# A change to a kernel

A Trainium2 kernel in Tile. Each change is traced through the code before it is run; then its result is given, and at the end why.

## The inputs

From the reference program:

~~~python
kernel_name = 'mk_conv_seq_d2_conv_nchw128_9ff37a'
~~~

The reference program's inputs, by name, type and shape:

~~~text
x: float32 [16, 128, 56, 56]
L0_conv_pos_w: float32 [128, 1, 3, 3]
L0_conv_pos_b: float32 [128]
L0_conv_ln1_g: float32 [128]
L0_conv_ln1_b: float32 [128]
L0_conv_qkv_w: float32 [128, 384]
L0_conv_qkv_b: float32 [384]
L0_conv_lepe_w: float32 [128, 1, 5, 5]
L0_conv_lepe_b: float32 [128]
L0_conv_wo_w: float32 [128, 128]
L0_conv_wo_b: float32 [128]
L0_conv_ln2_g: float32 [128]
L0_conv_ln2_b: float32 [128]
L0_conv_mlp_w1: float32 [128, 384]
L0_conv_mlp_b1: float32 [384]
L0_conv_mlp_w2: float32 [384, 128]
L0_conv_mlp_b2: float32 [128]
L1_conv_conv_w: float32 [128, 128, 3, 3]
L1_conv_conv_b: float32 [128]
L1_conv_gn_w: float32 [128]
L1_conv_gn_b: float32 [128]
L1_conv_in_proj_w: float32 [64, 16]
L1_conv_conv1d_w: float32 [32, 1, 4]
L1_conv_conv1d_b: float32 [32]
L1_conv_x_proj_w: float32 [33, 32]
L1_conv_dt_proj_w: float32 [32, 1]
L1_conv_dt_proj_b: float32 [32]
L1_conv_A_log: float32 [32, 16]
L1_conv_D: float32 [32]
L1_conv_out_proj_w: float32 [16, 32]
~~~

## The kernel

This version passes the check below. Parts that the changes do not touch are left out, as marked.

~~~python
from contextlib import ExitStack
from functools import partial
import numpy as np
import concourse.bass as bass
import concourse.tile as tile
from concourse import mybir
from concourse._compat import with_exitstack
F32 = mybir.dt.float32
U32 = mybir.dt.uint32
AF = mybir.ActivationFunctionType
ALU = mybir.AluOpType
AX = mybir.AxisListType
PSUM = bass.MemoryType.PSUM
P = 128
H = W = 56
HW = H * W
WIN = 7
NW = WIN * WIN
WP = 64
BLK = 448
NBLK = HW // BLK
HEADS = 4
HD = 32
TOPK = 4
HID = 384
SCALE = P ** -0.5
LN_EPS = 1e-6
GN_EPS = 1e-5
EXP_LN = "natural_log_exp_and_others"
SILU = "silu_and_others"
_PERM = np.concatenate([np.arange(0, P, 2), np.arange(1, P, 2)])
def _vectors(cols):
    return np.ascontiguousarray(np.stack(cols, axis=1))
# ... lines 34 to 47 left out
def _layer0_constants():
    mean = np.full((P, P), 1.0 / P, np.float32)
    return {"k_ident": np.eye(P, dtype=np.float32), "k_mean": mean, "k_centre": np.eye(P, dtype=np.float32) - mean}
_J, _L4, _D8 = np.arange(P) // 32, np.arange(P) // 8 % 4, np.arange(P) % 8
_D = 8 * _J + _D8
def _layer1_arrays(w):
# ... lines 54 to 68 left out
    xp = w["x_proj_w"]
    same = _L4[:, None] == _L4[None, :]
    wv = np.where(same, xp[0][_D][:, None], np.float32(0))
    wbc = np.zeros((P, 2, 4, 16), np.float32)
    alog = np.zeros((P, 4, 16, 8), np.float32)
# ... lines 74 to 94 left out
def _layer1_constants():
    group = _PERM // 32
    gmask = (group[:, None] == group[None, :]).astype(np.float32) / 32.0
    amask = np.zeros((P, 4, 16, 8), np.float32)
    sel = np.zeros((16, 8, 4, 4, 8), np.float32)
# ... lines 100 to 114 left out
def _load(nc, pool, ap, name):
    t = pool.tile(list(ap.shape), F32, tag=name, name=name)
    nc.sync.dma_start(t, ap)
    return t
def _act_set(tc, name):
    tc.keep_in_program_order(tc.nc.scalar.preload_act_table_set(name))
def _chain(tc, start):
    last = {}
    for i in tc.nc.cur_bb.bb.instructions[start:]:
        before = last.get(i.engine)
        if before is not None:
            tc.add_manual_dep(
                i, before, mybir.DependencyInfo(mybir.DependencyClass.NoSync, mybir.DependencyReason.DATA),
                reason="program order",
            )
        last[i.engine] = i.name
class Convolution:
    def __init__(self, nc, pool, t, x1):
        self.nc, self.t, self.x1, self.tails = nc, t, x1, {}
        self.pad = pool.tile([P, H + 2, W + 2], F32, tag="pad", name="pad")
        self.second = pool.tile([P, H + 2, W + 2], F32, tag="y", name="y")
        self.y = self.second.rearrange("c h w -> c (h w)")
        self.weights = pool.tile([P, 9, P], F32, tag="conv", name="conv")
        self.vec = pool.tile(list(t["b_vec"].shape), F32, tag="vec1", name="vec1")
        self.tails[0] = pool.tile([P, 64], F32, tag="tail0", name="tail_0")
    def bring(self):
        self.nc.sync.dma_start(self.weights, self.t["b_conv"])
        self.nc.sync.dma_start(self.vec, self.t["b_vec"])
    def load(self, b):
        self.nc.sync.dma_start(self.pad[:, 1 : H + 1, 1 : W + 1], self.x1[b].rearrange("c (h w) -> c h w", w=W))
    def taps(self, bank, i, taps):
        for k in taps:
            dy, dx = divmod(k, 3)
            self.nc.tensor.matmul(
                bank[:, 0:BLK], lhsT=self.weights[:, k, :],
                rhs=self.pad[:, 8 * i + dy : 8 * i + dy + 8, dx : dx + W], start=(k == 0), stop=(k == 8),
            )
    def keep(self, bank, b, i):
        y, tail, at, bias = self.y, self.tails[b], i * BLK, self.vec[:, 0:1]
        def put(dst, rows, src):
            self.nc.scalar.activation(dst[rows], bank[rows, src], AF.Identity, bias=bias[rows])
        lo, hi = slice(0, 64), slice(64, P)
        if i == NBLK - 1:
            put(y[:, at : HW - 64], lo, slice(0, BLK - 64))
            put(tail, lo, slice(BLK - 64, BLK))
        else:
            put(y[:, at : at + BLK], lo, slice(0, BLK))
        if i == 0:
            put(tail, hi, slice(0, 64))
            put(y[:, 0 : BLK - 64], hi, slice(64, BLK))
        else:
            put(y[:, at - 64 : at + BLK - 64], hi, slice(0, BLK))
@with_exitstack
def layer0(ctx: ExitStack, tc: tile.TileContext, x, t, x1, conv):
    nc = tc.nc
    NB = x.shape[0]
    AHEAD = 5
    OPS = [("begin", 0)] + [(kind, k) for k in range(1, 8) for kind in ("product", "sum")]
    xv = x.rearrange("b (c two) h w -> b two c h w", two=2)
    cst = ctx.enter_context(tc.tile_pool(name="l0c", bufs=1))
    w1 = ctx.enter_context(tc.tile_pool(name="l0w1", bufs=1))
    w2 = ctx.enter_context(tc.tile_pool(name="l0w2", bufs=2))
    w3 = ctx.enter_context(tc.tile_pool(name="l0w3", bufs=3))
    w6 = ctx.enter_context(tc.tile_pool(name="l0w6", bufs=AHEAD + 1))
    banks = ctx.enter_context(tc.tile_pool(name="l0p", bufs=1, space=PSUM))
    pads = (conv.pad, conv.second)
    for pad in pads:
        for edge in (pad[:, 0, :], pad[:, H + 1, :], pad[:, :, 0], pad[:, :, W + 1]):
            nc.gpsimd.memset(edge, 0.0)
    pos = _load(nc, cst, t["a_pos"], "pos")
    ident = _load(nc, cst, t["k_ident"], "ident0")
    for rows in (slice(0, 27), slice(27, H)):
        for two in range(2):
            nc.sync.dma_start(
                pads[0][64 * two : 64 * two + 64, 1 + rows.start : 1 + rows.stop, 1 : W + 1], xv[0, two][:, rows]
            )
    lep = _load(nc, cst, t["a_lepe"], "lep")
    vec = _load(nc, cst, t["a_vec"], "vec0")
    mean = _load(nc, cst, t["k_mean"], "mean")
    centre = _load(nc, cst, t["k_centre"], "centre")
    wqkv = _load(nc, cst, t["a_qkv"], "wqkv")
    wm1 = _load(nc, cst, t["a_w1"], "wm1")
    wo = _load(nc, cst, t["a_wo"], "wo0")
    wm2 = _load(nc, cst, t["a_w2"], "wm2")
    pos_b, ln1_g, ln1_b, lepe_b, wo_b, ln2_g, ln2_b, mlp_b2 = (vec[:, i : i + 1] for i in range(8))
    def bank(name):
        return banks.tile([P, 512], F32, tag=name, name=name)
    g0, ptt, pvt, po, *sums_ = (bank(k) for k in ("g0", "ptt", "pvt", "po", "lepe0", "lepe1"))
    ps = banks.tile([P, 2, 512], F32, tag="ps", name="ps")
    nc.vector.tensor_scalar_add(pos[:, 4:5], pos[:, 4:5], 1.0)
    diag = conv.weights
    for k in range(9):
        nc.vector.tensor_scalar_mul(diag[:, k, :], ident, pos[:, k : k + 1])
    eps = cst.tile([P, 1], F32, tag="eps0", name="eps0")
    nc.vector.memset(eps, LN_EPS)
    zero = cst.tile([P, 1], F32, tag="zero0", name="zero0")
    nc.vector.memset(zero, 0.0)
    vpads = [cst.tile([P, 12, W + 4], F32, tag=f"vpad{k}", name=f"vpad{k}") for k in range(3)]
    for v in vpads:
        nc.gpsimd.memset(v, 0.0)
    images = [{"b": b, "xh": {}, "y2": {}, "q": {}} for b in range(NB)]
    held = {}
    def load(b, two):
        nc.sync.dma_start(pads[b % 2][64 * two : 64 * two + 64, 1 : H + 1, 1 : W + 1], xv[b, two])
    def tap(im, i, k):
        dy, dx = divmod(k, 3)
        return pads[im["b"] % 2][:, 8 * i + dy : 8 * i + dy + 8, dx : dx + W]
    def fresh(im, i):
        pool = w3 if i in (0, 1, 2, NBLK - 1) else w2
        im["xh"][i] = pool.tile([P, BLK], F32, tag=f"xh{i}", name=f"xh_{im['b']}_{i}")
    def spread_taps(im, i, at, taps):
        if taps[0] == 0:
            fresh(im, i)
        for k in taps:
            nc.tensor.matmul(
                at[:, 0:BLK], lhsT=diag[:, k, :], rhs=tap(im, i, k), start=(k == 0), stop=(k == 8),
                skip_group_check=True,
            )
        if taps[-1] == 8:
            nc.scalar.activation(im["xh"][i], at[:, 0:BLK], AF.Identity, bias=pos_b)
    def begin(im, i, engine):
        fresh(im, i)
        out = im["xh"][i].rearrange("c (h w) -> c h w", w=W)
        engine.tensor_scalar(out, tap(im, i, 0), pos[:, 0:1], pos_b, ALU.mult, ALU.add)
    def position(im, i, taps):
        out = im["xh"][i].rearrange("c (h w) -> c h w", w=W)
        for k in taps:
            nc.vector.scalar_tensor_tensor(out, tap(im, i, k), pos[:, k : k + 1], out, ALU.mult, ALU.add)
    def beside(im, i, op):
        kind, k = OPS[op]
        if kind == "begin":
            begin(im, i, nc.gpsimd)
        elif kind == "product":
            held["tap"] = w1.tile([P, BLK], F32, tag="tap", name=f"tap_{im['b']}_{i}_{k}")
            out = held["tap"].rearrange("c (h w) -> c h w", w=W)
            nc.gpsimd.tensor_scalar(out, tap(im, i, k), pos[:, k : k + 1], zero, ALU.mult, ALU.add)
        else:
            nc.gpsimd.tensor_add(im["xh"][i], im["xh"][i], held["tap"])
    def centred(at, im, i):
        held["pc"] = at[:, 0:BLK]
        nc.tensor.matmul(held["pc"], lhsT=centre, rhs=im["xh"][i], start=True, stop=True)
    def squared(n):
        sq = held["sq"] = w1.tile([P, BLK], F32, tag="sq", name=f"sq_{n}")
        nc.scalar.activation(sq, held["pc"], AF.Square)
    def variance(at):
        held["pv"] = at[:, 0:BLK]
        nc.tensor.matmul(held["pv"], lhsT=mean, rhs=held["sq"], start=True, stop=True)
    def deviation(n):
        rstd = held["rstd"] = w1.tile([P, BLK], F32, tag="rstd", name=f"rstd_{n}")
        nc.scalar.activation(rstd, held["pv"], AF.Ln, bias=eps)
        nc.scalar.activation(rstd, rstd, AF.Exp, scale=-0.5)
    by_row = "c (r w x) -> c w r x"
    def windows(im, i):
        n = f"{im['b']}_{i}"
        y = held["y"] = w1.tile([P, BLK], F32, tag="y1", name=f"y1_{n}")
        nc.vector.tensor_mul(
            y.rearrange("c (w r x) -> c w r x", w=WIN, r=8),
            held["pc"].rearrange(by_row, r=8, w=WIN),
            held["rstd"].rearrange(by_row, r=8, w=WIN),
        )
        if i == 0:
            im["sum"] = w2.tile([P, NW], F32, tag="ysum", name=f"ysum_{n}")
            im["kv"] = w2.tile([P, NW, WP, 2], F32, tag="kv", name=f"kv_{n}")
        nc.vector.tensor_reduce(
            im["sum"][:, WIN * i : WIN * i + WIN], y.rearrange("c (w p) -> c w p", p=WP), AX.X, ALU.add
        )
    def project(at, s):
        held["pq", s] = at[:, 0:BLK]
        nc.tensor.matmul(at[:, 0:BLK], lhsT=wqkv[:, s, :], rhs=held["y"], start=True, stop=True)
    def keep(im, i, s):
        src = held["pq", s].rearrange("c (w p) -> c w p", p=WP)
        if s == 0:
            q = im["q"][i] = w1.tile([P, WIN, WP], F32, tag=f"q{i}", name=f"q_{im['b']}_{i}")
            nc.scalar.activation(q, src, AF.Identity, bias=bias[:, 0:1], scale=SCALE)
        else:
            kv = im["kv"][:, WIN * i : WIN * i + WIN, :, s - 1]
            nc.scalar.activation(kv, src, AF.Identity, bias=bias[:, s : s + 1])
    def sums(im):
        b = im["b"]
        for s in range(2):
            nc.tensor.matmul(g0[:, 64 * s : 64 * s + NW], lhsT=wqkv[:, s, :], rhs=im["sum"], start=True, stop=True)
        qs = held["qs"] = w1.tile([P, 2, NW], F32, tag="qs", name=f"qs_{b}")
        for s, scale in ((0, SCALE), (1, 1.0)):
            nc.scalar.activation(
                qs[:, s, :], g0[:, 64 * s : 64 * s + NW], AF.Identity, bias=bias64[:, s : s + 1], scale=scale
            )
    def route(im):
        b, qs = im["b"], held["qs"]
        out = g0[0:NW, 128 : 128 + NW]
        nc.tensor.matmul(out, lhsT=qs[:, 0, :], rhs=qs[:, 1, :], start=True, stop=True)
        logits = w1.tile([NW, NW], F32, tag="logits", name=f"logits_{b}")
        nc.vector.tensor_copy(logits, out)
        top = w1.tile([NW, 8], F32, tag="top", name=f"top_{b}")
        ix = im["ix"] = w2.tile([NW, 8], U32, tag="ix", name=f"ix_{b}")
        nc.vector.max(top, logits)
        nc.vector.max_index(ix, top, logits)
        nc.vector.tensor_scalar_min(ix, ix, NW - 1)
        line = im["line"] = w1.tile([1, NW, TOPK], U32, tag="line", name=f"line_{b}")
        nc.sync.dma_start(line, ix[:, 0:TOPK])
    def gather(im, w):
        sel = im["sel", w] = w6.tile([P, TOPK, WP, 2], F32, tag="sel", name=f"sel_{im['b']}_{w}")
        if w % 2 == 0:
            n = min(2, NW - w)
            _, im["at"] = nc.values_load_multi_w_load_instructions(
                im["line"][:, w : w + n, :].rearrange("o w j -> o (w j)"), engines=(mybir.EngineType.SP,),
                min_val=0, max_val=NW - 1, skip_runtime_bounds_check_because="the indices are at most 48",
            )
        vs = im["at"][TOPK * (w % 2) :]
        for j in range(TOPK):
            nc.sync.dma_start(
                sel[:, j, :, :].rearrange("c p s -> c (p s)"),
                im["kv"][:, bass.ds(vs[j], 1), :, :].rearrange("c o p s -> c (o p s)"),
            )
    def scores(im, w):
        q, sel = im["q"][w // WIN][:, w % WIN, :], im["sel", w]
        for h in range(HEADS):
            p, s = divmod(h, 2)
            rows = slice(HD * h, HD * h + HD)
            nc.tensor.matmul(
                ps[64 * s : 64 * s + 64, p, 0:256], lhsT=q[rows], rhs=sel[rows, :, :, 0].rearrange("c j p -> c (j p)"), start=True, stop=True
            )
    def largest(im, w):
        st = im["st", w] = w3.tile([P, 3, 2], F32, tag="sst", name=f"sst_{im['b']}_{w}")
        nc.vector.tensor_reduce(st[:, 0, :], ps[:, :, 0:256], AX.X, ALU.max, negate=True)
    def exponentials(im, w):
        st = im["st", w]
        im["e", w] = [w3.tile([P, 256], F32, tag=f"e{p}", name=f"e{p}_{im['b']}_{w}") for p in range(2)]
        for p, e in enumerate(im["e", w]):
            nc.scalar.activation(
                e, ps[:, p, 0:256], AF.Exp, bias=st[:, 0, p : p + 1], accum_out=st[:, 1, p : p + 1]
            )
    def inverse(im, w):
        st = im["st", w]
        nc.vector.reciprocal(st[:, 2, :], st[:, 1, :])
    def weights(im, w):
        for p, e in enumerate(im["e", w]):
            nc.gpsimd.tensor_scalar(e, e, im["st", w][:, 2, p : p + 1], zero, ALU.mult, ALU.add)
    def transpose_values(im, w):
        for k in range(w, w + (1 if w % WIN == WIN - 1 else 2)):
            sel = im["sel", k]
            for h in range(2):
                at = P * (2 * (k - w) + h)
                nc.tensor.transpose(
                    pvt[:, at : at + P], sel[:, 2 * h : 2 * h + 2, :, 1].rearrange("c j p -> c (j p)"), ident
                )
    def keep_values(im, w):
        v = w2.tile([P, 2, 2, P], F32, tag="v", name=f"v_{im['b']}_{w}")
        n = 1 if w % WIN == WIN - 1 else 2
        nc.scalar.copy(v[:, 0:n].rearrange("k n h c -> k (n h c)"), pvt[:, 0 : 2 * P * n])
        for k in range(n):
            im["v", w + k] = v[:, k]
    def transpose_weights(im, w):
        for p, e in enumerate(im["e", w]):
            for h in range(2):
                nc.tensor.transpose(
                    ptt[:, P * (2 * p + h) : P * (2 * p + h + 1)], e[:, h * P : (h + 1) * P], ident
                )
    def keep_weights(im, w):
        at = im["att", w] = w2.tile([P, 2, 2, P], F32, tag="att", name=f"att_{im['b']}_{w}")
        nc.scalar.copy(at.rearrange("k p h q -> k (p h q)"), ptt)
    def attend(im, w):
        at, v = im["att", w], im["v", w]
        out = po[:, (w % WIN) * WP : (w % WIN + 1) * WP]
        for h in range(2):
            for head in range(HEADS):
                p, s = divmod(head, 2)
                rows = slice(HD * head, HD * head + HD)
                nc.tensor.matmul(
                    out[rows], lhsT=v[:, h, rows], rhs=at[:, p, h, s * WP : (s + 1) * WP],
                    start=(h == 0), stop=(h == 1), skip_group_check=True,
                )
    def vpad(im, r):
        return vpads[(im["b"] * NBLK + r) % 3]
    def surround(im, r):
        v = vpad(im, r)
        def put(lines, i, rows):
            nc.gpsimd.tensor_copy(
                v[:, lines, 2 : W + 2].rearrange("c r (w x) -> c w r x", x=8),
                im["kv"][:, WIN * i : WIN * i + WIN, :, 1].rearrange("c w (r x) -> c w r x", x=8)[:, :, rows, :],
            )
        put(slice(2, 10), r, slice(0, 8))
        if r == 0:
            nc.gpsimd.memset(v[:, 0:2, :], 0.0)
        else:
            put(slice(0, 2), r - 1, slice(6, 8))
        if r == NBLK - 1:
            nc.gpsimd.memset(v[:, 10:12, :], 0.0)
        else:
            put(slice(10, 12), r + 1, slice(0, 2))
    def convolve(im, r, k):
        v = vpad(im, r)
        acc = sums_[(im["b"] * NBLK + r) % 2][:, 0:BLK].rearrange("c (h w) -> c h w", w=W)
        dy, dx = divmod(k, 5)
        src = v[:, dy : dy + 8, dx : dx + W]
        if k == 0:
            nc.vector.tensor_scalar(acc, src, lep[:, 0:1], lepe_b, ALU.mult, ALU.add)
            return
        out = acc
        if k == 24:
            lepe = im["lepe", r] = w2.tile([P, BLK], F32, tag="lepe", name=f"lepe_{im['b']}_{r}")
            out = lepe.rearrange("c (h w) -> c h w", w=W)
        nc.vector.scalar_tensor_tensor(out, src, lep[:, k : k + 1], acc, ALU.mult, ALU.add)
    def collect(im, r):
        o = held["o"] = w1.tile([P, BLK], F32, tag="o", name=f"o_{im['b']}_{r}")
        nc.vector.tensor_add(
            o.rearrange("c (r w x) -> c r w x", r=8, w=WIN),
            po[:, 0:BLK].rearrange("c (w r x) -> c r w x", w=WIN, r=8),
            im["lepe", r].rearrange("c (r w x) -> c r w x", r=8, w=WIN),
        )
    def project_out(at):
        held["pw"] = at[:, 0:BLK]
        nc.tensor.matmul(held["pw"], lhsT=wo, rhs=held["o"], start=True, stop=True)
    def residual(im, r):
        xh = im["xh"][r]
        nc.vector.scalar_tensor_tensor(xh, held["pw"], wo_b, xh, ALU.add, ALU.add)
    def second(im, r):
        y2 = im["y2"][r] = w1.tile([P, BLK], F32, tag=f"y2{r}", name=f"y2_{im['b']}_{r}")
        nc.vector.tensor_mul(y2, held["pc"], held["rstd"])
    hidden = (ps[:, 0, :], pvt, ptt)
    def expand(im, i, s):
        if s == 0:
            im["hid", i] = w2.tile([P, 3, BLK], F32, tag="hid", name=f"hid_{im['b']}_{i}")
        ph = hidden[s][:, 0:BLK]
        nc.tensor.matmul(ph, lhsT=wm1[:, s, :], rhs=im["y2"][i], start=True, stop=True)
        nc.scalar.activation(im["hid", i][:, s, :], ph, AF.Gelu, bias=bias[:, 3 + s : 4 + s])
    def contract(im, i, k):
        pm = (g0, po)[k % 2][:, 0:BLK]
        for s in range(3):
            nc.tensor.matmul(pm, lhsT=wm2[:, s, :], rhs=im["hid", i][:, s, :], start=(s == 0), stop=(s == 2))
        r = w3.tile([P, BLK], F32, tag="r", name=f"r_{im['b']}_{i}")
        nc.vector.scalar_tensor_tensor(r, pm, mlp_b2, im["xh"][i], ALU.add, ALU.add)
        nc.sync.dma_start(x1[im["b"]][:, i * BLK : (i + 1) * BLK], r)
    TAPS = (4, 2, 2, 3, 3, 3, 2)
    slot = [0]
    def convolve_on(count):
        for at in range(slot[0], slot[0] + count):
            r = at // 25
            r -= (r - at) % 2
            if 0 <= r < NB * NBLK:
                convolve(images[r // NBLK], r % NBLK, (at - 25 * r) // 2)
        slot[0] += count
    ROUND = NBLK * len(OPS)
    LEAD, FIRST = 41, 20
    ENDS = ((7, 15, 23, 30, 38, 45), (1, 5, 15, 26, 36, 45))
    begun = [ROUND]
    def beside_to(n, count):
        if n < NB:
            while begun[0] < n * ROUND + count:
                at = begun[0] % ROUND
                beside(images[begun[0] // ROUND], at // len(OPS), at % len(OPS))
                begun[0] += 1
    def open_step(im, t):
        scores(im, t)
        largest(im, t)
    def step(im, nxt, t):
        r, c = divmod(t, WIN)
        b = im["b"]
        n = f"{b}_{t}"
        out, row = (im, r - 1) if r else (images[b - 1], NBLK - 1)
        old, new = r > 0 or b > 0, nxt is not None
        if t + AHEAD < NW:
            gather(im, t + AHEAD)
        if t == 0 and early and not new:
            conv.load(0)
        if t in (20, 24) and b + 2 < NB:
            load(b + 2, t // 4 - 5)
        if c < 3 and new and r:
            keep(nxt, r - 1, c)
        if c == 2 and old:
            residual(out, row)
        if c == 3 and old:
            squared(n)
        if c == 4 and old:
            deviation(n)
        if c == 5 and new:
            squared(n)
        if c == 6 and new:
            deviation(n)
        if t > 0 or b == 0:
            open_step(im, t)
        if t > 1:
            attend(im, t - 2)
        if c == 1 and r:
            collect(im, r - 1)
        if c == 4 and old:
            second(out, row)
        if c == 6 and new:
            windows(nxt, r)
        convolve_on(TAPS[c] - 1)
        if new:
            ends, lead = (ENDS[1], LEAD) if b else (ENDS[0], FIRST)
            if t in ends:
                position(nxt, 1 + ends.index(t), (8,))
            if t < 45:
                beside_to(b + 1, lead + -(-(ROUND - lead) * (t + 1) // 45))
            else:
                beside_to(b + 2, 3 * (t - 44) // 2)
        exponentials(im, t)
        inverse(im, t)
        if t in (1, 8, 17, 27):
            surround(im, 3 + (1, 8, 17, 27).index(t))
        if t in (36, 44) and new:
            surround(nxt, (t - 36) // 8)
        weights(im, t)
        if c == 1 and new and r:
            project(g0, 2)
        waits = c in (1, 4, 6)
        if not waits:
            piece(im, nxt, out, row, c, r)
        if t > 0:
            transpose_weights(im, t - 1)
            keep_weights(im, t - 1)
        if c % 2 == 0:
            transpose_values(im, t)
            keep_values(im, t)
        convolve_on(1)
        if waits:
            piece(im, nxt, out, row, c, r)
    def piece(im, nxt, out, row, c, r):
        old, new = r > 0 or im["b"] > 0, nxt is not None
        if c == 0 and new and r:
            project(g0, 1)
        if c == 1 and old:
            project_out(pvt)
        if early and not new:
            first(r if c > 4 else r - 1, {5: (0, 1, 2), 6: (3, 4), 0: (5, 6, 7), 1: (8,)}.get(c, ()))
        if c == 2 and old:
            centred(g0, out, row)
        if c == 3 and old:
            variance(pvt)
        if c == 4 and new:
            centred(g0, nxt, r)
        if c == 5 and new:
            variance(pvt)
        if c == 6 and new:
            project(g0, 0)
    early = NB > 2
    def first(i, taps):
        if i >= 0 and taps:
            conv.taps(g0, i, taps)
            if taps[-1] == 8:
                conv.keep(g0, 0, i)
    def mlp(im, nxt):
        b, last = im["b"], NBLK - 1
        blocks = [(images[b - 1], last)] if b else []
        blocks += [(im, i) for i in range(last)]
        far = images[b + 2] if b + 2 < NB else None
        if nxt:
            keep(nxt, last, 0)
        _act_set(tc, "gelu_and_others")
        count = len(blocks)
        for m in range(count + 1):
            if m == 0:
                attend(im, NW - 2)
            if m == 1:
                attend(im, NW - 1)
                collect(im, last)
                if nxt:
                    sums(nxt)
            if m < count:
                expand(*blocks[m], 0)
                expand(*blocks[m], 1)
            if m == 0:
                transpose_weights(im, NW - 1)
                keep_weights(im, NW - 1)
                if nxt:
                    for s in (1, 2):
                        project(g0, s)
                        keep(nxt, last, s)
                convolve_on(10)
                beside_to(b + 2, 12)
                if nxt:
                    surround(nxt, 2)
                elif early:
                    first(last, range(5, 9))
            if m < count:
                expand(*blocks[m], 2)
            if m == 1 and nxt:
                route(nxt)
            if m == 2 and nxt:
                for w in range(AHEAD):
                    gather(nxt, w)
            if m > 0:
                contract(*blocks[m - 1], m)
            if 1 <= m <= 5:
                convolve_on((7, 7, 6, 6, 6)[m - 1])
            if 1 <= m <= 6:
                beside_to(b + 2, 12 + -(-(LEAD - 12) * m // 6))
            if far and m == 6:
                position(far, 0, (8,))
            if nxt and m == count - 1:
                open_step(nxt, 0)
        _act_set(tc, EXP_LN)
    start = len(nc.cur_bb.bb.instructions)
    _act_set(tc, EXP_LN)
    im = images[0]
    means = {}
    def norm_begun(i):
        centred((g0, ps[:, 0, :])[i % 2], im, i)
        means[i] = held["pc"]
        squared(f"0_{i}")
    for k in range(len(OPS)):
        beside(im, NBLK - 1, k)
    begin(im, 3, nc.vector)
    position(im, 3, range(1, 4))
    spread_taps(im, 0, sums_[1], range(9))
    bias = cst.tile([P, 6], F32, tag="bias", name="bias")
    for i in range(6):
        w, b = (wqkv[:, i, :], ln1_b) if i < 3 else (wm1[:, i - 3, :], ln2_b)
        nc.tensor.matmul(po[:, i : i + 1], lhsT=w, rhs=b, start=True, stop=True)
    norm_begun(0)
    spread_taps(im, 1, sums_[1], range(9))
    if NB > 1:
        load(1, 0)
        load(1, 1)
    nc.vector.tensor_add(bias, po[:, 0:6], vec[:, 8:14])
    nc.vector.tensor_scalar_mul(bias[:, 0:1], bias[:, 0:1], SCALE)
    nc.vector.tensor_scalar_mul(wqkv, wqkv, ln1_g)
    nc.vector.tensor_scalar_mul(wm1, wm1, ln2_g)
    bias64 = cst.tile([P, 2], F32, tag="bias64", name="bias64")
    nc.vector.tensor_scalar_mul(bias64, bias[:, 0:2], float(WP))
    position(im, 3, range(4, 9))
    variance(ptt)
    deviation("0_0")
    norm_begun(1)
    begin(im, 4, nc.vector)
    position(im, 4, (1, 2))
    for i in range(NBLK):
        held["pc"] = means[i]
        windows(im, i)
        if i + 1 < NBLK:
            variance(ptt)
            deviation(f"0_{i + 1}")
        if 0 < i < NBLK - 2:
            if i + 2 == NBLK - 1:
                position(im, i + 2, (8,))
            norm_begun(i + 2)
        if i < 2:
            position(im, 4, range(3 + 3 * i, 6 + 3 * i))
        for s, at in ((0, pvt), (1, po), (2, pvt)):
            project(at, s)
            keep(im, i, s)
        if i in (0, 2):
            spread_taps(im, {0: 2, 2: 5}[i], sums_[1], range(9))
        if i == 0:
            norm_begun(2)
        if i in (1, 2, 3):
            surround(im, i - 1)
        if i > 1:
            if NB > 1:
                beside_to(1, 3 * (i - 1))
            convolve_on((8, 8, 9, 9, 9)[i - 2])
    sums(im)
    route(im)
    for w in range(AHEAD):
        gather(im, w)
    convolve_on(13)
    conv.bring()
    if NB > 1:
        beside_to(1, FIRST)
        position(images[1], 0, (8,))
    for b in range(NB):
        im, nxt = images[b], images[b + 1] if b + 1 < NB else None
        for w in range(NW):
            step(im, nxt, w)
        mlp(im, nxt)
        if b:
            images[b - 1].clear()
    r = NBLK - 1
    project_out(pvt)
    residual(im, r)
    centred(g0, im, r)
    squared("end")
    variance(pvt)
    deviation("end")
    second(im, r)
    _act_set(tc, "gelu_and_others")
    for s in range(3):
        expand(im, r, s)
    contract(im, r, 0)
    _chain(tc, start)
@with_exitstack
def layer1(ctx: ExitStack, tc: tile.TileContext, x1, t, out, conv):
    nc = tc.nc
    NB = out.shape[0]
    outv = out.rearrange("b (c two) h w -> b two c (h w)", two=2)
    cst = ctx.enter_context(tc.tile_pool(name="l1c", bufs=1))
    w1 = ctx.enter_context(tc.tile_pool(name="l1w1", bufs=1))
    w2 = ctx.enter_context(tc.tile_pool(name="l1w2", bufs=2))
    w3 = ctx.enter_context(tc.tile_pool(name="l1w3", bufs=3))
    w4 = ctx.enter_context(tc.tile_pool(name="l1w4", bufs=4))
    dram = ctx.enter_context(tc.tile_pool(name="l1d", bufs=3, space=bass.MemoryType.DRAM))
    ps_a = ctx.enter_context(tc.tile_pool(name="l1pa", bufs=2, space=PSUM))
    ps_x = ctx.enter_context(tc.tile_pool(name="l1px", bufs=1, space=PSUM))
    ps_q = ctx.enter_context(tc.tile_pool(name="l1pq", bufs=1, space=PSUM))
    wx = _load(nc, cst, t["b_wx"], "wx")
    wz = _load(nc, cst, t["b_wz"], "wz")
    wv = _load(nc, cst, t["b_wv"], "wv")
    wbc = _load(nc, cst, t["b_wbc"], "wbc")
    adec = _load(nc, cst, t["b_alog"], "adec")
    mask = _load(nc, cst, t["k_amask"], "amask")
    wo = _load(nc, cst, t["b_wo"], "wo1")
    vec = conv.vec
    ident = _load(nc, cst, t["k_ident"], "ident1")
    gmask = _load(nc, cst, t["k_gmask"], "gmask")
    sel = _load(nc, cst, t["k_sel"], "sel")
    cbm = _load(nc, cst, t["k_cbm"], "cbm")
    gn_w, gn_b, c1_b, d_w, dt_b = (vec[:, i : i + 1] for i in range(1, 6))
    for w, name in ((wx, "b_kx"), (wv, "b_dtw")):
        k = w1.tile(list(w.shape), F32, tag="fold", name=name)
        nc.sync.dma_start(k, t[name])
        nc.vector.tensor_mul(w, w, k)
    nc.scalar.activation(adec, adec, AF.Exp)
    nc.vector.scalar_tensor_tensor(adec, adec, -1.0, mask, ALU.mult, ALU.mult)
    dd = cst.tile([P, P], F32, tag="dd", name="dd")
    nc.vector.tensor_scalar_mul(dd, ident, d_w)
    ends = cst.tile([P, 2, P], F32, tag="ends", name="ends")
    for h in range(2):
        nc.vector.tensor_scalar_mul(ends[:, h, :], ident, vec[:, 6 + h : 7 + h])
    eps = cst.tile([P, 1], F32, tag="eps1", name="eps1")
    nc.vector.memset(eps, GN_EPS)
    neg = cst.tile([P, 1], F32, tag="neg", name="neg")
    nc.vector.memset(neg, -1.0)
    y, tails = conv.y, conv.tails
    pq = [ps_q.tile([P, 512], F32, tag=f"q{k}", name=f"pq{k}") for k in range(2)]
    def convolve(b, i, taps):
        if b not in tails:
            tails[b] = w2.tile([P, 64], F32, tag="tail", name=f"tail_{b}")
        conv.taps(pq[0], i, taps)
        if taps[-1] == 8:
            conv.keep(pq[0], b, i)
    groups = [{"n": f"{b}_{g}", "b": b, "g": g} for b in range(NB) for g in range(NBLK)]
    def own(jp):
        return slice(2 * jp, 2 * jp + 2)
    def sequences(p):
        pt = pq[0][:, :]
        first, g = 7 * p["g"] // 2, p["g"]
        for k in range(4):
            if g == NBLK - 1 and k == 3:
                for r in (0, 64):
                    nc.tensor.matmul(
                        pt[r : r + 64, 384:448], lhsT=tails[p["b"]], rhs=ident[:, r : r + 64],
                        start=True, stop=True,
                    )
            else:
                at = P * (first + k)
                nc.tensor.transpose(pt[:, k * P : (k + 1) * P], y[:, at : at + P], ident)
        p["seq"] = w1.tile([P, BLK], F32, tag="seq", name=f"seq_{p['n']}")
        nc.scalar.copy(p["seq"], pt[:, 64 * (g % 2) : 64 * (g % 2) + BLK])
    def inner(p, which, w, pool, bias):
        p[which] = pool.tile([P, 2, BLK], F32, tag=which, name=f"{which}_{p['n']}")
        _act_set(tc, SILU)
        for h in range(2):
            rows = slice(64 * h, 64 * h + 64) if which == "zs" else slice(0, P)
            nc.tensor.matmul(pq[h][:, 0:BLK], lhsT=w[rows, h, :], rhs=p["seq"][rows], start=True, stop=True)
        for h in range(2):
            nc.scalar.activation(p[which][:, h, :], pq[h][:, 0:BLK], AF.Silu, bias=bias)
    def rate(p, h):
        if h == 0:
            for k in ("dt", "dtx"):
                p[k] = w2.tile([P, 2, BLK], F32, tag=k, name=f"{k}_{p['n']}")
        e, u, ln = (w2.tile([P, BLK], F32, tag=k, name=f"{k}_{p['n']}_{h}") for k in ("e", "u", "ln"))
        p["soft", h] = e, u, ln
        pv = pq[0][:, 0:BLK]
        nc.tensor.matmul(pv, lhsT=wv, rhs=p["xc"][:, h, :], start=True, stop=True)
        nc.scalar.activation(e, pv, AF.Abs, bias=dt_b)
        nc.scalar.activation(p["dt"][:, h, :], pv, AF.Relu, bias=dt_b)
    def rate_exp(p, h):
        e, u, ln = p["soft", h]
        nc.scalar.activation(e, e, AF.Exp, scale=-1.0)
        nc.scalar.activation(u, e, AF.Identity, bias=1.0)
    def rate_log(p, h):
        e, u, ln = p["soft", h]
        nc.scalar.activation(u, u, AF.Identity, bias=neg)
        nc.scalar.activation(ln, e, AF.Ln, bias=1.0)
    def rate_sum(p, h):
        e, u, ln = p["soft", h]
        dt, dtx = p["dt"][:, h, :], p["dtx"][:, h, :]
        nc.gpsimd.tensor_sub(u, u, e)
        nc.gpsimd.tensor_sub(ln, ln, u)
        nc.gpsimd.tensor_add(dt, dt, ln)
        nc.gpsimd.tensor_mul(dtx, dt, p["xc"][:, h, :])
    def gate(p, k):
        pb = pq[k][:, 0:BLK]
        for h in range(2):
            nc.tensor.matmul(
                pb[64 * h : 64 * h + 64], lhsT=wbc[:, k, :], rhs=p["xc"][:, h, :], start=True, stop=True
            )
        s = p["gate", k] = w1.tile([P, BLK], F32, tag="bc"[k] + "s", name=f"{'bc'[k]}s_{p['n']}")
        nc.scalar.copy(s, pb)
        d = p["dram", k] = dram.tile([16, 8, BLK], F32, tag="d" + "bc"[k], name=f"d{'bc'[k]}_{p['n']}")
        nc.sync.dma_start(d.rearrange("s l n -> l s n"), s)
    def bring(p, k, tokens):
        n = len(tokens)
        tile_ = w3.tile([P, 2, BLK], F32, tag="bc"[k] + "b", name=f"{'bc'[k]}b_{p['n']}_{tokens[0]}")
        src = p["dram", k][:, tokens[0] : tokens[0] + n, :].rearrange("s l n -> s (l n)")
        nc.sync.dma_start(
            tile_[:, 0:n, :].rearrange("p l n -> p (l n)"), src.unsqueeze(1).to_broadcast([16, 8, n * BLK])
        )
        for i, l in enumerate(tokens):
            p["gate", k, l] = tile_[:, i, :]
    def product(p):
        p["cb"] = p["gate", 1]
        nc.gpsimd.tensor_mul(p["cb"], p["gate", 0], p["gate", 1])
    def direct(p):
        nc.tensor.matmul(pq[0][:, 0:BLK], lhsT=cbm, rhs=p["cb"], start=True, stop=True)
        p["cbs"] = w1.tile([P, BLK], F32, tag="cbs", name=f"cbs_{p['n']}")
        nc.scalar.copy(p["cbs"], pq[0][:, 0:BLK])
    def direct_mul(p):
        p["ud"] = w1.tile([P, 2, BLK], F32, tag="ud", name=f"ud_{p['n']}")
        nc.gpsimd.tensor_mul(p["ud"], p["dtx"], p["cbs"].unsqueeze(1).to_broadcast([P, 2, BLK]))
    px = {}
    def decay(p, l, jp):
        h, l4 = divmod(l, 4)
        a = p["a", l, jp] = ps_a.tile([P, 2, 512], F32, tag="a", name=f"a_{p['n']}_{l}_{jp}")[:, :, 0:BLK]
        for k in range(2):
            rows = slice(32 * (2 * jp + k), 32 * (2 * jp + k) + 32)
            nc.tensor.matmul(a[:, k, :], lhsT=adec[rows, l4, :], rhs=p["dt"][rows, h, :], start=True, stop=True)
    def decay_exp(p, l, jp):
        nc.scalar.activation(p["a", l, jp], p["a", l, jp], AF.Exp)
    def spread(p, l, jp):
        h, l4 = divmod(l, 4)
        x = ps_x.tile([P, 2, 512], F32, tag="x", name=f"x_{p['n']}_{l}_{jp}")[:, :, 0:BLK]
        for k in range(2):
            rows = slice(32 * (2 * jp + k), 32 * (2 * jp + k) + 32)
            nc.tensor.matmul(x[:, k, :], lhsT=mask[rows, l4, :], rhs=p["dtx"][rows, h, :], start=True, stop=True)
        px["x"] = x
    def inject(p, l, jp):
        if jp == 0:
            p["h", l] = w4.tile([P, 4, BLK], F32, tag="h", name=f"h_{p['n']}_{l}")
        weight = p["gate", 0, l].unsqueeze(1).to_broadcast([P, 2, BLK])
        nc.vector.tensor_mul(p["h", l][:, own(jp), :], px["x"], weight)
    def advance(p, l, jp):
        a, before = p["a", l, jp], p["h", l - 1][:, own(jp), :]
        if l == 7:
            if jp == 0:
                p["h", l] = w4.tile([P, 4, BLK], F32, tag="h", name=f"h_{p['n']}_{l}")
            nc.vector.tensor_mul(p["h", l][:, own(jp), :], a, before)
        else:
            nc.vector.tensor_mul(a, a, before)
    def complete(p, l, jp):
        if l < 7:
            h = p["h", l][:, own(jp), :]
            nc.vector.tensor_add(h, p["a", l, jp], h)
    def weigh(p, l):
        c = p["c", l] = w4.tile([P, 4, BLK], F32, tag="cst", name=f"cst_{p['n']}_{l}")
        nc.gpsimd.tensor_mul(c, p["h", l], p["gate", 1, l].unsqueeze(1).to_broadcast([P, 4, BLK]))
    def gather(p, l):
        h, l4 = divmod(l, 4)
        py = pq[1][:, 0:BLK]
        for j in range(4):
            nc.tensor.matmul(
                py[32 * j : 32 * j + 32], lhsT=sel[:, l4, :], rhs=p["c", l][:, j, :],
                start=False, stop=(l % 4 == 3), skip_group_check=True,
            )
    def skip(p, h):
        nc.tensor.matmul(
            pq[1][:, 0:BLK], lhsT=dd, rhs=p["xc"][:, h, :], start=True, stop=False, skip_group_check=True
        )
        nc.tensor.matmul(
            pq[1][:, 0:BLK], lhsT=ends[:, h, :], rhs=p["ud"][:, h, :], start=False, stop=False, skip_group_check=True
        )
    def collect(p, h):
        if h == 0:
            p["ym"] = w1.tile([P, 2, BLK], F32, tag="ym", name=f"ym_{p['n']}")
        nc.vector.tensor_mul(p["ym"][:, h, :], pq[1][:, 0:BLK], p["zs"][:, h, :])
    xrs = {}
    def project_out(p, part):
        b, g, ym = p["b"], p["g"], p["ym"]
        if g == 0 and part == 0:
            xrs[b] = w2.tile([P, HW], F32, tag="xr", name=f"xr_{b}")
# ... lines 886 to 888 left out
        def product(at, out, cols):
            for h in range(2):
                if out is None:
                    dst = po[64 * h : 64 * h + 64, at : at + 64]
                else:
                    dst = po[out, at + 64 * h : at + 64 * h + 64]
                nc.tensor.matmul(dst, lhsT=ym[:, h, cols], rhs=wo, start=True, stop=True)
# ... lines 896 to 899 left out
        rows = slice(64 * odd, 64 * odd + 64)
        product(384, rows if g < NBLK - 1 else None, slice(0, 64) if odd else slice(384, 448))
        nc.scalar.copy(xr[:, P * whole : P * whole + 3 * P], po[:, 0 : 3 * P])
        if g < NBLK - 1:
# ... lines 904 to 908 left out
    def statistics(b, i):
        if i == 0:
            norms[b] = (
                w2.tile([P, NBLK, 6], F32, tag="stats", name=f"stats_{b}"),
                w2.tile([P, 2], F32, tag="mv", name=f"mv_{b}"),
                w2.tile([P, 6], F32, tag="gst", name=f"gst_{b}"),
            )
        stats, mv, gst = norms[b]
        nc.vector.bn_stats(stats[:, i, :], xrs[b][:, i * BLK : (i + 1) * BLK])
        if i == NBLK - 1:
            nc.vector.bn_aggr(mv, stats)
    def group_mean(b, bank):
        stats, mv, gst = norms[b]
        nc.tensor.matmul(pq[bank][:, 0:1], lhsT=gmask, rhs=mv[:, 0:1], start=True, stop=True)
        nc.scalar.copy(gst[:, 0:1], pq[bank][:, 0:1])
    def deviation(b):
        stats, mv, gst = norms[b]
        nc.gpsimd.tensor_sub(gst[:, 1:2], mv[:, 0:1], gst[:, 0:1])
        nc.gpsimd.tensor_mul(gst[:, 1:2], gst[:, 1:2], gst[:, 1:2])
        nc.gpsimd.tensor_add(gst[:, 1:2], gst[:, 1:2], mv[:, 1:2])
    def group_var(b, bank):
        stats, mv, gst = norms[b]
        nc.tensor.matmul(pq[bank][:, 0:1], lhsT=gmask, rhs=gst[:, 1:2], start=True, stop=True)
        nc.scalar.activation(gst[:, 2:3], pq[bank][:, 0:1], AF.Ln, bias=eps)
        nc.scalar.activation(gst[:, 3:4], gst[:, 2:3], AF.Exp, scale=-0.5)
    def affine(b):
        stats, mv, gst = norms[b]
        nc.gpsimd.tensor_mul(gst[:, 4:5], gst[:, 3:4], gn_w)
        nc.gpsimd.tensor_mul(gst[:, 5:6], gst[:, 0:1], gst[:, 4:5])
        nc.gpsimd.tensor_sub(gst[:, 5:6], gn_b, gst[:, 5:6])
    half = HW // 2
    def residual(b, k):
        pool, tag = (w2, "xr") if b == NB - 1 and k == 1 else (w1, "res")
        res = norms[b, k] = pool.tile([P, half], F32, tag=tag, name=f"res_{b}_{k}")
        nc.sync.dma_start(res[0:64], x1[b][0:64, k * half : (k + 1) * half])
        if k == 0:
            nc.sync.dma_start(res[64:P], x1[b][64:P, 64 : half + 64])
        else:
            nc.sync.dma_start(res[64:P, 0 : half - 64], x1[b][64:P, half + 64 : HW])
            nc.sync.dma_start(res[64:P, half - 64 : half], x1[b][64:P, 0:64])
    def normalise(b, k):
        gst, xr = norms[b][2], xrs[b][:, k * half // 4 : (k + 1) * half // 4]
        nc.scalar.activation(xr, xr, AF.Silu, bias=gst[:, 5:6], scale=gst[:, 4:5])
    def store(b, k, q):
        part = slice(q * half // 2, (q + 1) * half // 2)
        xr = xrs[b][:, k * half : (k + 1) * half][:, part]
        nc.gpsimd.tensor_add(xr, xr, norms[b, k][:, part])
        if k == q == 1:
            xr = xrs[b]
            nc.sync.dma_start(outv[b, 0], xr[0:64])
            nc.sync.dma_start(outv[b, 1, :, 64:HW], xr[64:P, 0 : HW - 64])
            nc.sync.dma_start(outv[b, 1, :, 0:64], xr[64:P, HW - 64 : HW])
    def finish(b):
        gst = norms[b][2]
        _act_set(tc, SILU)
        for k in range(2):
            out, res = xrs[b][:, k * half : (k + 1) * half], norms[b, k]
            for q in range(2):
                part = slice(q * half // 2, (q + 1) * half // 2)
                nc.scalar.activation(out[:, part], out[:, part], AF.Silu, bias=gst[:, 5:6], scale=gst[:, 4:5])
                nc.vector.tensor_add(res[:, part], res[:, part], out[:, part])
            at = k * half
            nc.sync.dma_start(outv[b, 0, :, at : at + half], res[0:64])
            if k == 0:
                nc.sync.dma_start(outv[b, 1, :, 64 : half + 64], res[64:P])
            else:
                nc.sync.dma_start(outv[b, 1, :, half + 64 : HW], res[64:P, 0 : half - 64])
                nc.sync.dma_start(outv[b, 1, :, 0:64], res[64:P, half - 64 : half])
    def work(i, k):
        def at(n):
            return groups[n] if 0 <= n < len(groups) else None
        p, nxt, far, prev = at(i), at(i + 1), at(i + 2), at(i - 1)
        pe, dve, pool = [], [], []
        if prev:
# ... lines 983 to 991 left out
            if prev["g"] == NBLK - 1:
                if k == 12 and b < NB - 1:
                    residual(b, 0)
        two = at(i - 2)
        if prev and prev["g"] % 2 and k == 13:
            dve.append(partial(statistics, prev["b"], prev["g"] - 1))
        if two and (two["g"] % 2 or two["g"] == NBLK - 1) and k == 0:
            dve.append(partial(statistics, two["b"], two["g"]))
        if two and two["g"] == NBLK - 1:
            b = two["b"]
            if k == 3:
                pool.append(partial(deviation, b))
        three = at(i - 3)
        if three and three["g"] == NBLK - 1:
            if k == 1:
                pe.insert(0, partial(group_var, three["b"], 0))
            if k == 2:
                pool.append(partial(affine, three["b"]))
                if three["b"] == NB - 1:
                    pool.append(partial(finish, three["b"]))
        eighth = []
        for n in range(3, 7):
            past = at(i - n)
            if past and past["g"] == NBLK - 1 and past["b"] < NB - 1 and k in (4, 12):
                eighth.append(partial(normalise, past["b"], 2 * (n - 3) + k // 12))
        for n in range(4, 8):
            past = at(i - n)
            if past and past["g"] == NBLK - 1 and past["b"] < NB - 1 and k == 2:
                pool.append(partial(store, past["b"], (n - 4) // 2, n % 2))
                if n == 5:
# ... lines 1022 to 1041 left out
        if nxt:
# ... lines 1043 to 1062 left out
            if k == 13 and not p:
                pe.append(partial(direct, nxt))
        if p and k in (5, 6, 7, 8, 9) and p["b"] + 1 < NB:
            taps = {5: (0, 1), 6: (2, 3), 7: (4,), 8: (5, 6), 9: (7, 8)}[k]
            pe.append(partial(convolve, p["b"] + 1, p["g"], taps))
        if p and p["g"] == NBLK - 1 and k == 11 and p["b"] + 2 < NB:
            conv.load(p["b"] + 2)
        if two and two["g"] == NBLK - 1 and k == 2:
            pe.append(partial(group_mean, two["b"], 0))
        if far:
            if k == 11:
# ... lines 1074 to 1079 left out
    def state_step(i, k):
        i, k = i + k // 14, k % 14
        return (groups[i], 1 + k // 2, k % 2) if i < len(groups) else None
    def input_step(i, k):
        i, k = i + k // 14, k % 14
        return (groups[i], k // 2, k % 2) if i < len(groups) else None
    start = len(nc.cur_bb.bb.instructions)
    if NB < 3:
        conv.load(0)
        for i in range(NBLK):
            convolve(0, i, range(9))
    if NB > 1:
        conv.load(1)
    for i in range(-2, len(groups) + 3):
        for k in range(14):
            now = 0 <= i < len(groups)
            pe, dve, pool = work(i, k)
            inputs = input_step(i, k + 4) if now or (i == -1 and k >= 10) else None
            further = input_step(i, k + 5) if now or (i == -1 and k >= 9) else None
            decays = state_step(i, k + 2) if now or (i == -1 and k >= 12) else None
            if now:
                advance(*state_step(i, k))
# ... lines 1102 to 1121 left out
def network(ctx: ExitStack, tc: tile.TileContext, t, out):
    NB = out.shape[0]
    dram = ctx.enter_context(tc.tile_pool(name="dram", bufs=1, space=bass.MemoryType.DRAM))
    x1 = [dram.tile([P, HW], F32, tag=f"x1_{b}", name=f"x1_{b}") for b in range(NB)]
    conv = Convolution(tc.nc, ctx.enter_context(tc.tile_pool(name="conv", bufs=1)), t, x1)
    layer0(tc, t["x"], t, x1, conv)
    layer1(tc, x1, t, out, conv)
def kernel(**inputs):
# ... lines 1130 to 1144 left out
    for name, a in arrays.items():
        t[name] = nc.dram_tensor(name, a.shape, mybir.dt.from_np(a.dtype), kind="ExternalInput").ap()
    out = nc.dram_tensor("out", x.shape, F32, kind="ExternalOutput").ap()
# ... lines 1148 to 1152 left out
~~~

## The check

Each version is built for the chip and then run in the instruction-level simulator with its race detector on. The run must end, and the outputs must be finite and agree with the reference within bounds. A version can fail by a data race, a semaphore race, a deadlock, NaN or inf, wrong values, a read of memory that it has not written, or a refusal by the build. The simulator fills memory that was never written with NaN and refuses most reads of bytes that still belong to an earlier tile. Tile gives a tile its slot at its first write; tiles of one tag take their slots in the order in which the code first writes them, while other ready work may be reordered; a deadlock over slots is found when the kernel is built.

## Change 1, to the kernel above

~~~diff
--- before.py
+++ after.py
@@ -214,8 +214,11 @@
         nc.gpsimd.memset(v, 0.0)
     images = [{"b": b, "xh": {}, "y2": {}, "q": {}} for b in range(NB)]
     held = {}
-    def load(b, two):
-        nc.sync.dma_start(pads[b % 2][64 * two : 64 * two + 64, 1 : H + 1, 1 : W + 1], xv[b, two])
+    def load(b, two, half=None):
+        lo, hi = (0, H) if half is None else (half * H // 2, (half + 1) * H // 2)
+        nc.sync.dma_start(
+            pads[b % 2][64 * two : 64 * two + 64, 1 + lo : 1 + hi, 1 : W + 1], xv[b, two][:, lo:hi]
+        )
     def tap(im, i, k):
         dy, dx = divmod(k, 3)
         return pads[im["b"] % 2][:, 8 * i + dy : 8 * i + dy + 8, dx : dx + W]
@@ -454,7 +457,7 @@
                 convolve(images[r // NBLK], r % NBLK, (at - 25 * r) // 2)
         slot[0] += count
     ROUND = NBLK * len(OPS)
-    LEAD, FIRST = 41, 20
+    LEAD, FIRST = 41, 26
     ENDS = ((7, 15, 23, 30, 38, 45), (1, 5, 15, 26, 36, 45))
     begun = [ROUND]
     def beside_to(n, count):
@@ -476,8 +479,8 @@
             gather(im, t + AHEAD)
         if t == 0 and early and not new:
             conv.load(0)
-        if t in (20, 24) and b + 2 < NB:
-            load(b + 2, t // 4 - 5)
+        if t in ((20, 24) if b else (30, 34, 38, 42)) and b + 2 < NB:
+            load(b + 2, t // 4 - 5) if b else load(2, t // 4 % 2, t // 8 % 2)
         if c < 3 and new and r:
             keep(nxt, r - 1, c)
         if c == 2 and old:
@@ -637,6 +640,7 @@
     variance(ptt)
     deviation("0_0")
     norm_begun(1)
+    spread_taps(im, 2, sums_[1], range(9))
     begin(im, 4, nc.vector)
     position(im, 4, (1, 2))
     for i in range(NBLK):
@@ -654,10 +658,10 @@
         for s, at in ((0, pvt), (1, po), (2, pvt)):
             project(at, s)
             keep(im, i, s)
-        if i in (0, 2):
-            spread_taps(im, {0: 2, 2: 5}[i], sums_[1], range(9))
         if i == 0:
             norm_begun(2)
+        elif i < 4:
+            spread_taps(im, 5, sums_[1], range(3 * i - 3, 3 * i))
         if i in (1, 2, 3):
             surround(im, i - 1)
         if i > 1:
~~~

### Trace

1. The hunks in order.
 - `load(b, two, half=None)`: same pad tile `pads[b % 2]`, now optionally 28 rows of it, from `xv[b, two][:, lo:hi]`.
 - `LEAD, FIRST = 41, 26`: the number of `beside` operations (gpsimd; tags `tap`, `xh{i}`) issued for image 1 before the steps, and the ramp during them.
 - The condition in `step`: for b = 0, loads of image 2 move from t = 20, 24 to t = 30, 34, 38, 42, in halves.
 - A new `spread_taps(im, 2, sums_[1], range(9))` before `begin(im, 4, nc.vector)`: PE into bank `lepe1`, ACT into `xh2`.
 - In the loop over i, block 2's taps go away at i = 0. Block 5's nine taps at i = 2 become `spread_taps(im, 5, sums_[1], range(3 * i - 3, 3 * i))` under `elif i < 4`.

2. Half loads: are all four quarters covered? `load(2, t // 4 % 2, t // 8 % 2)` gives:
 - t = 30: 7 % 2 = 1, 3 % 2 = 1, so (1, 1).
 - t = 34: 8 % 2 = 0, 4 % 2 = 0, so (0, 0).
 - t = 38: 9 % 2 = 1, 4 % 2 = 0, so (1, 0).
 - t = 42: 10 % 2 = 0, 5 % 2 = 1, so (0, 1).
 
 The four pairs are distinct. With half = 0 the rows are 0 to 28, with half = 1 they are 28 to 56 (`half * H // 2` is 28, `(half + 1) * H // 2` is 56). Source and destination are both [64, 28, 56]. With `half=None` the range is 0 to 56, as before. For b > 0, t = 20 and 24 give two = 0 and 1. All bytes are written.

3. Does any reader of `pads[0]` for image 2 come before t = 42? Image 2 is first read by `beside_to(b + 2, 3 * (t - 44) // 2)` in the branch t >= 45, with b = 0. At t = 45 the count is 3 // 2 = 1, one `begin`. All four loads were traced earlier, so the tile's access history makes this a dependency on the DMAs. Image 0's taps on `pads[0]` all sit in the prologue, before any step, so the overwrite follows its readers. The half loads close.

4. `FIRST = 26`. `OPS` has 1 + 14 = 15 entries and ROUND = 105. Before the steps, the calls up to `beside_to(1, 26)` issue operations 0 to 25 of image 1. Operation 25 is block 1, entry 10, a `sum`, so no product is left half used, and the single-slot `tap` tile would also survive a split. Image 1's `load(1, 0)` and `load(1, 1)` are traced earlier.

5. The ramp: `lead + -(-(ROUND - lead) * (t + 1) // 45)` with lead = 26 gives 26 + 2 = 28 at t = 0, 26 + 13 = 39 at t = 6, and 26 + 79 = 105 at t = 44. `position(nxt, 1, (8,))` at t = 7 needs block 1 begun, and 39 >= 30. Block 6 is positioned at t = 45, after 105 operations. `centred(g0, nxt, r)` at t = 7r + 4 reads block 1 at t = 11, after that. Running ahead needs one more tile per `xh` tag: image 0 holds one, image 1 the second, and the tags have 2 or 3 buffers. This closes.

6. Block 2's taps moved up. `spread_taps(im, 2, ...)` writes `xh2`. Its first reader is `norm_begun(2)` at i = 0, later in the code. Bank `lepe1` was last used by block 1's taps and its ACT read; the tile history orders the reuse. `diag` is written by the loop over nine taps earlier. The pad holds image 0 from both row loads. This closes.

7. Block 5's taps, by hand:
 - i = 0: `norm_begun(2)`, no taps.
 - i = 1: range(0, 3). `taps[0] == 0`, so `fresh` makes the tile handle for `xh5`; matmuls 0, 1, 2 go to `lepe1` with start at k = 0. `taps[-1]` is 2, so no activation.
 - i = 2: range(3, 6), no activation.
 - i = 3: range(6, 9), stop at k = 8, then the activation `im["xh"][i]` with `bias=pos_b`, the first write of `xh5`.

8. Is bank `lepe1` disturbed while that group is open, from i = 1 to i = 3? `convolve_on` gets 8, 8, 9, 9, 9 at i = 2 to 6. At slots 0 to 15 (i = 2, 3) even slots give r = 0 and odd ones r = -1, skipped. r = 0 uses `sums_[0]`, bank `lepe0`. r = 1 starts at slot 25, at i = 5. By then block 5's activation is traced. `project`, `variance` and `norm_begun` use `pvt`, `po`, `ptt`, `g0` and `ps`. The accumulation is intact. `conv.bring()` overwrites `diag` only after the loop, so the weights also hold.

9. Who reads `xh5`, and when? The loop has `if 0 < i < NBLK - 2:` with `norm_begun(i + 2)`. NBLK = 7, so i runs over 1 to 4: i = 1 takes block 3, i = 2 block 4, i = 3 block 5, i = 4 block 6. Within iteration 3 the code order is `windows(im, 3)`, `variance(ptt)`, `deviation("0_4")`, `norm_begun(5)`, then the three projections, and only then `spread_taps(im, 5, sums_[1], range(6, 9))`. `norm_begun(5)` calls `centred(ps[:, 0, :], im, 5)`, a matmul with `rhs=im["xh"][5]`.

10. Could something else have written `xh5` by then? `begin` and `position` for image 0 serve blocks 3, 4 and, through `beside`, block 6 (`position(im, i + 2, (8,))` needs i = 4). Block 5 is written only by the activation of `spread_taps`. The handle exists from i = 1, so Python raises no KeyError, but no instruction has written the tile. In the former code the nine taps and the activation came at the end of i = 2, one iteration ahead of the read.

11. Could the scheduler place the read after the activation? Dependencies follow traced order: the read is traced first, so the later activation is a write after it. `_chain` also keeps each engine's program order: on PE the centring matmul precedes taps 6 to 8, and the activation needs tap 8's result. The read therefore precedes the write on every schedule. `xh5` is the first tile of its tag, with no slot given by a write at that point.

12. Weighing. Half loads, the larger FIRST, the early block 2 and the open bank `lepe1` all close. One fault remains and is certain: the block 5 centring matmul at i = 3 reads a tile that nothing has written. Were it let through, NaN would follow, but the read itself is met first. The forecast is a read of never-written memory.

Verdict before the run: it reads memory that it has not written, or goes out of bounds (chance of passing: 3 in 100).

### Result

The version read memory that it had not written, or went out of bounds.

~~~text
RuntimeError: Attempt to read data for sbuf tensor xh_0_5_296 (id: 54) accessed memory that's uninitialized
~~~

## Trying a fix

Step 9 found this fault: `xh_0_5_296` in the message is image 0's block 5 tile, read by `norm_begun(5)` at i = 3. A repair can finish the nine taps and their activation by the end of i = 2; shifting the thirds one iteration earlier keeps the spreading.

~~~diff
--- before.py
+++ after.py
@@ -661,6 +661,6 @@
         if i == 0:
             norm_begun(2)
-        elif i < 4:
-            spread_taps(im, 5, sums_[1], range(3 * i - 3, 3 * i))
+        if i < 3:
+            spread_taps(im, 5, sums_[1], range(3 * i, 3 * i + 3))
         if i in (1, 2, 3):
             surround(im, i - 1)
~~~

Taps 0 to 8 now fall in i = 0, 1 and 2, and the activation writes `xh5` before `norm_begun(5)`. The group opens in `lepe1` after block 2's activation, which is traced before the loop, and `convolve_on(8)` at i = 2 touches only `lepe0`. The ramp with FIRST = 26 stays ahead of every `position` in `ENDS[0]`. A second fault hidden by the first one is the remaining risk, and a small one. Chance of passing: 93 in 100.

The patched version passed the check.

The run confirms that the taps of block 5, issued at i = 0, 1 and 2, pass the check; the patched version was not run on a chip. The patch cures the fault and adds no dependency by hand; the read needs only the last three taps and the activation ahead of it, and the earlier thirds move to keep the spreading. It gives up the share of taps at i = 3, which moves forward with the others. Issuing the last three taps ahead of `norm_begun(i + 2)` inside iteration 3 would be another place. No hunk was tested alone.

## Why change 1 failed

The deciding rule, that a tile needs an earlier write before it is read, is in the stated check. Before the change all nine taps and the activation stood at the end of i = 2, ahead of the read. By the code a chip would be harmed too: it would centre stale bytes, which feed `squared` and `windows` of block 5 (not run).

The trace in hindsight. Steps 9, 10 and 11 decided it, and they hold: the place of the read against the last third of the taps, the absence of any other writer, and the order that `_chain` fixes. A recount agrees on ROUND = 105, operation 25 as a `sum`, the ramp values 28, 39 and 105, the four distinct load quarters, and slot 25 reached only at i = 5. The patched version keeps the half loads, FIRST = 26, the early block 2 and a split group in `lepe1`, so its pass settles those doubts for the simulator only.

To carry over. When an accumulation is split over loop iterations and only its last part writes the result tile, find the iteration and the place within it of the first read, and check that the last part is issued before it.
